# A change to a kernel

A Trainium2 kernel in Tile for eight cores. Each change is traced through the code before it is run; then its result is given, and at the end why.

## The inputs

From the reference program:

~~~python
kernel_name = 'mk_seq_preln_d1_jaxref_r8_8f780b'
~~~

The reference program's inputs, by name, type and shape, before any split over the cores:

~~~text
L0_attn_x: bfloat16 [4, 1024, 128]
L0_attn_ln_w: bfloat16 [128]
L0_attn_ln_b: bfloat16 [128]
L0_attn_wq: bfloat16 [16, 128, 8]
L0_attn_wk: bfloat16 [16, 128, 8]
L0_attn_wv: bfloat16 [16, 128, 8]
L0_attn_wo: bfloat16 [128, 128]
L0_ffn_rw: bfloat16 [8, 128]
L0_ffn_rb: bfloat16 [8]
L0_ffn_w1: bfloat16 [8, 128, 512]
L0_ffn_b1: bfloat16 [8, 512]
L0_ffn_w2: bfloat16 [8, 512, 128]
L0_ffn_b2: bfloat16 [8, 128]
L0_ffn_sw1: bfloat16 [128, 512]
L0_ffn_sb1: bfloat16 [512]
L0_ffn_sw2: bfloat16 [512, 128]
L0_ffn_sb2: bfloat16 [128]
~~~

## The kernel

This version passes the check below. Lines that stand in the diff are not repeated here, as marked.

~~~python
from concourse import mybir, bass
F32 = mybir.dt.float32
BF = mybir.dt.bfloat16
H16 = mybir.dt.float16
U32 = mybir.dt.uint32
I32 = mybir.dt.int32
ACT = mybir.ActivationFunctionType
ALU = mybir.AluOpType
AX = mybir.AxisListType
ET = mybir.EngineType
EPS = 1e-5
CAP = 512.0
SC = 1.0 / (8.0 ** 0.5)
SLO, SHI = 1e-30, 1e30
PAY = 68
def input_shard_spec():
    return {"L0_attn_x": (("core_a", "core_b"), None, None)}
def kernel(tc, ins, outs):
    nc = tc.nc
    pid = nc.partition_id()
    par = pid % 2
    V, G, PE, S = nc.vector, nc.gpsimd, nc.tensor, nc.scalar
    with tc.tile_pool(name="sb", bufs=1) as sb, \
            tc.tile_pool(name="wk", bufs=2) as wk, \
            tc.tile_pool(name="pp", bufs=4) as ppool, \
            tc.tile_pool(name="ps", bufs=1, space=bass.MemoryType.PSUM) as ps:
        xd = ins["L0_attn_x"]
        x_k = sb.tile([128, 8, 128], BF, name="x_k")
        x_o = sb.tile([128, 4, 128], BF, name="x_o")
        x_rows = xd[0]
# ... lines 31 to 45 stand in the diff
        rw_raw = sb.tile([8, 128], BF, name="rw_raw")
        nc.sync.dma_start(out=rw_raw[:], in_=ins["L0_ffn_rw"][:])
        rb_bc = sb.tile([128, 8], BF, name="rb_bc")
        nc.sync.dma_start(out=rb_bc[:], in_=ins["L0_ffn_rb"][:].rearrange("(o e) -> o e", o=1).broadcast_to([128, 8]))
        w1r = sb.tile([128, 9, 512], BF, name="w1r")
        w1l = sb.tile([128, 9, 512], BF, name="w1l")
        b1r = sb.tile([9, 512], BF, name="b1r")
        w2r = sb.tile([128, 9, 4, 128], BF, name="w2r")
        b2bc = sb.tile([128, 9, 128], BF, name="b2bc")
        nc.sync.dma_start(out=w1r[:, 0:8, :], in_=ins["L0_ffn_w1"][:].rearrange("e d f -> d e f"))
        nc.sync.dma_start(out=w1l[:, 0:8, :], in_=ins["L0_ffn_w1"][:, 127:128, :].rearrange("e o f -> o e f").broadcast_to([128, 8, 512]))
        nc.sync.dma_start(out=w1r[:, 8, :], in_=ins["L0_ffn_sw1"][:])
        nc.sync.dma_start(out=w1l[:, 8, :], in_=ins["L0_ffn_sw1"][127:128, :].broadcast_to([128, 512]))
        nc.sync.dma_start(out=b1r[0:8, :], in_=ins["L0_ffn_b1"][:])
        nc.sync.dma_start(out=b1r[8:9, :], in_=ins["L0_ffn_sb1"][:].rearrange("(o f) -> o f", o=1))
        nc.sync.dma_start(out=w2r[:, 0:8], in_=ins["L0_ffn_w2"][:].rearrange("e (p c) d -> p e c d", c=4))
        nc.sync.dma_start(out=w2r[:, 8], in_=ins["L0_ffn_sw2"][:].rearrange("(p c) d -> p c d", c=4))
# ... lines 63 to 100 stand in the diff
        x1 = sb.tile([128, 4, 128], F32, name="x1")
        uT = sb.tile([128, 512], H16, name="uT")
        mine = sb.tile([128, PAY], BF, name="mine")
# ... lines 104 to 110 stand in the diff
                V.bn_stats(st[:, i, :], x_k[:, 2 * t + i, :])
            for i in range(2):
                V.bn_aggr(mv[:, i, :], st[:, i, :])
            pw = wk.tile([128, 2], F32, name="pw")
# ... lines 115 to 120 stand in the diff
            prepd[t] = yn
        def prep_tr(t):
            yn = prepd[t]
            tp = ps.tile([128, 2, 128], H16, name="tp", tag="misc")
            for i in range(2):
                PE.transpose(tp[:, i, :], yn[:, i], id16[:])
            yT = wk.tile([128, 2, 128], H16, name="yT")
            V.tensor_scalar(yT[:], tp[:], ln_wb[:, 0:1], ln_wb[:, 1:2], ALU.mult, ALU.add)
            prepd[t] = yT
        def prep_qk(t):
            yT = prepd[t]
            kq = ps.tile([128, 2, 256], F32, name="kq", tag="acc" if t == 0 else "misc")
            yf = yT[:].rearrange("p a b -> p (a b)")
            PE.matmul(kq[:, 0, :], lhsT=wraw["q"], rhs=yf, start=True, stop=True)
            PE.matmul(kq[:, 1, :], lhsT=wraw["k"], rhs=yf, start=True, stop=True)
            QT = wk.tile([128, 128], H16, name="QT")
            V.tensor_copy(QT[:], kq[:, 0, :].rearrange("p (i two) -> p two i", two=2)[:, bass.ds(par, 1), :].rearrange("p o i -> p (o i)"))
            if t == 0:
# ... lines 139 to 150 stand in the diff
        def own_ln():
            st = wk.tile([128, 4, 6], F32, name="st4")
            mv = wk.tile([128, 4, 2], F32, name="mv4")
            for i in range(4):
                V.bn_stats(st[:, i, :], x_o[:, i, :])
            for i in range(4):
                V.bn_aggr(mv[:, i, :], st[:, i, :])
            pw = wk.tile([128, 4], F32, name="pw4")
# ... lines 159 to 181 stand in the diff
            units.append((t, 2 * t, 1, False))
            units.append((t, 2 * t + 1, 0, True))
            for kb in range(2 * t):
                units.append((t, kb, 0, False))
                units.append((t, kb, 1, False))
        def scores(u):
            t, kb, hg, half = u
            sc = ps.tile([128, 2, 512], F32, name="sc", tag="sc", bufs=3)
            for b_ in range(2):
                if half:
                    rhs = QBD[:, t, 8 * b_:8 * b_ + 8, 64:128]
                    o = sc[:, b_, :].rearrange("p (h q) -> p h q", q=64)
                else:
                    h0 = 8 * hg + 4 * b_
                    rhs = QBD[:, t, h0:h0 + 4, :]
                    o = sc[:, b_, :].rearrange("p (h q) -> p h q", q=128)
                PE.matmul(o, lhsT=KT[:, kb * 128:(kb + 1) * 128], rhs=rhs, start=True, stop=True)
            return sc
        def expo(u, sc):
# ... lines 201 to 206 stand in the diff
                return pz[t % 2]
            pv = p[:].rearrange("p (h q) -> p h q", q=128)
            if kb == 2 * t:
                V.tensor_tensor(pv[:, :, 0:64], pv[:, :, 0:64], cmask[:].unsqueeze(1).broadcast_to([128, 8, 64]), ALU.mult)
            return p
        acc = {}
        def av(u, p):
            t, kb, hg, half = u
            if "a" not in acc:
                acc["a"] = ps.tile([128, 2, 16, 16], F32, name="acc", tag="acc")
# ... lines 217 to 223 stand in the diff
            else:
                for k in range(8):
                    h = 8 * hg + k
                    PE.matmul(a[:, t % 2, h, 0:9], lhsT=p[:, k * 128:(k + 1) * 128], rhs=VA[:, kb, h, 0:9], start=False, stop=False, skip_group_check=True)
        pd = {}
        def post0(t):
            a = acc["a"]
            aS = wk.tile([128, 16, 9], F32, name="aS")
            V.tensor_copy(aS[:], a[:, t % 2, :, 0:9])
            rec = wk.tile([128, 16], F32, name="rec")
            V.reciprocal(rec[:], aS[:, :, 8])
# ... lines 235 to 240 stand in the diff
            V.scalar_tensor_tensor(ok[:], aS[:, :, 8], SHI, okl[:], ALU.is_le, ALU.mult)
            with nc.allow_low_precision("counts up to 16 are exact in bf16"):
                V.tensor_reduce(mine[:, 64 + t:65 + t], ok[:], AX.X, ALU.add)
        def post1(t):
            at = pd[t]
            atp = ps.tile([128, 128], H16, name="atp", tag="misc")
            PE.transpose(atp[:], at[:].rearrange("p h e -> p (h e)"), id16[:])
            aT = wk.tile([128, 128], H16, name="aT")
            V.tensor_copy(aT[:], atp[:])
            pd[t] = aT
        def post2(t):
            aT = pd[t]
            op = ps.tile([128, 128], F32, name="op", tag="misc")
            PE.matmul(op[:], lhsT=aT[:], rhs=wo_raw[:], start=True, stop=True)
            V.tensor_tensor(x1[:, t, :], op[:], zx[:, t, :], ALU.add)
            st = wk.tile([128, 6], F32, name="st2")
            V.bn_stats(st[:], x1[:, t, :])
            mv = wk.tile([128, 2], F32, name="mv2")
            V.bn_aggr(mv[:], st[:])
            ve = wk.tile([128, 1], F32, name="ve")
# ... lines 261 to 266 stand in the diff
        def post3(t):
            u = pd[t]
            up = ps.tile([128, 128], F32, name="up", tag="misc")
            PE.transpose(up[:], u[:], id32[:])
            u32 = wk.tile([128, 128], F32, name="u32")
            V.tensor_copy(u32[:], up[:])
            V.tensor_scalar(uT[:, t * 128:(t + 1) * 128], u32[:], m127[:, 0:1], m127[:, 1:2], ALU.mult, ALU.add)
            pd[t] = u32
        def post4(t):
            u32 = pd[t]
            lg = ps.tile([128, 8], F32, name="lg", tag="misc")
            PE.matmul(lg[:], lhsT=u32[:], rhs=rwT[:], start=True, stop=True)
            lgs = wk.tile([128, 8], F32, name="lgs")
            V.tensor_tensor(lgs[:], lg[:], rb_bc[:], ALU.add)
            mx = wk.tile([128, 8], F32, name="mx")
            V.max(mx[:], lgs[:])
            ix = wk.tile([128, 8], U32, name="ix")
            V.max_index(ix[:], mx[:], lgs[:])
            ixf = wk.tile([128, 2], F32, name="ixf")
# ... lines 286 to 371 stand in the diff
            rt = {}
            def prefix(Ebh, key):
                s1 = wk.tile([128, 8, 16], BF, name="s1")
                s1v = s1[:].rearrange("p e (b t) -> p b t e", t=4)
                for b_ in range(4):
                    V.tensor_tensor(s1v[:, b_], Ebh[:, b_, 0], Ebh[:, b_, 1], ALU.add)
                inc_ = wk.tile([128, 8, 16], BF, name="inc_")
                V.tensor_tensor_scan(inc_[:].rearrange("p e b -> p (e b)"), smask[:].rearrange("p e b -> p (e b)"),
                                     s1[:].rearrange("p e b -> p (e b)"), 0.0, ALU.mult, ALU.add)
# ... lines 381 to 387 stand in the diff
                    mm(Pv[:, b_, 0], strict_m1[:], s1v[:, b_])
                    mm(Pv[:, b_, 1], strict_m1[:], Ebh[:, b_, 1])
                    mm(Pv[:, b_, 1], incl_m1[:], Ebh[:, b_, 0])
                    mm(Pv[:, b_, 0], onesb[:], incv[:, b_])
# ... lines 392 to 403 stand in the diff
                posp = wk.tile([128, 32], F32, name="posp")
                V.tensor_reduce(posp[:], tmp[:].rearrange("p r t e -> p (r t) e"), AX.X, ALU.add)
                ovf = sb.tile([128, 32], F32, name="ovf")
                V.tensor_single_scalar(ovf[:], posp[:], CAP, op=ALU.is_ge)
                used = sb.tile([128, 8], F32, name="used")
                V.tensor_single_scalar(used[:], P1[:, 32, :], CAP, op=ALU.min)
                E2m = sb.tile([128, 32, 8], BF, name="E2m")
# ... lines 411 to 419 stand in the diff
                V.tensor_copy(e1o[:], E1[:, bass.ds(pid, 1)].rearrange("p o t e -> p (o t) e"))
                e2o = wk.tile([128, 4, 8], F32, name="e2o")
                V.tensor_copy(e2o[:], E2m[:, ow, :])
                oo = wk.tile([128, 4], F32, name="oo")
                V.tensor_copy(oo[:], ovf[:, ow])
                pu = wk.tile([128, 4, 8], F32, name="pu")
                V.tensor_tensor(pu[:], P2[:, ow, :], used[:].unsqueeze(1).broadcast_to([128, 4, 8]), ALU.add)
                V.tensor_tensor(pu[:], pu[:], e2o[:], ALU.mult)
                val = wk.tile([128, 4], F32, name="val")
                V.tensor_reduce(val[:], pu[:], AX.X, ALU.add)
                tk = wk.tile([128, 4], F32, name="tk")
                V.tensor_single_scalar(tk[:], val[:], CAP, op=ALU.is_lt)
                t2 = wk.tile([128, 4], F32, name="t2")
                V.tensor_tensor(t2[:], tk[:], oo[:], ALU.mult)
                V.tensor_tensor(M[:, :, 8], oo[:], t2[:], ALU.subtract)
                a1 = wk.tile([128, 4, 8], F32, name="a1")
                V.tensor_tensor(a1[:], e1o[:], oo[:].unsqueeze(2).broadcast_to([128, 4, 8]), ALU.mult)
# ... lines 437 to 494 stand in the diff
                    for c in range(4):
# ... lines 496 to 503 stand in the diff
~~~

## The check

Each version is built for the chip and then run in the instruction-level simulator with its race detector on. The run must end, and the outputs must be finite and agree with the reference within bounds. A version can fail by a data race, a semaphore race, a deadlock, NaN or inf, wrong values, a read of memory that it has not written, or a refusal by the build. The simulator fills memory that was never written with NaN and refuses most reads of bytes that still belong to an earlier tile. Tile gives a tile its slot at its first write; tiles of one tag take their slots in the order in which the code first writes them, while other ready work may be reordered; a deadlock over slots is found when the kernel is built. The race detector takes semaphore waits and drains, with what follows from them, as order. Queue order serves between TensorE's matmuls and transposes, except in the row-tile case below; on another engine it does not order a compute instruction's write after an earlier compute instruction's read, whatever the distance. It also counts as data races, when nothing orders them, two engines on one PSUM bank and 32-partition quadrant, reads included; two matmuls from different row tiles of one tiling mode into one bank and quadrant; and two Pool instructions in which different Q7 cores both read or both write the same 16 partitions, the cores being counted from each operand's start partition. A wait on an engine's compute instruction covers its earlier compute instructions. Most reads of SBUF or PSUM bytes last written under another tensor's name are refused, padding included.

## Change 1, to the kernel above

~~~diff
--- before.py
+++ after.py
@@ -31,15 +31,17 @@
         x_par = x_rows.rearrange("(t p two) d -> two p t d", two=2, p=128)
         x_blk = x_rows.rearrange("(k p) d -> p k d", p=128)
         nc.sync.dma_start(out=x_k[:, 0:2], in_=x_blk[:, 0:2])
+        lnwb = sb.tile([128, 2], BF, name="lnwb")
+        nc.scalar.dma_start(out=lnwb[:, 0:1], in_=ins["L0_attn_ln_w"][:].rearrange("(p o) -> p o", o=1))
+        nc.scalar.dma_start(out=lnwb[:, 1:2], in_=ins["L0_attn_ln_b"][:].rearrange("(p o) -> p o", o=1))
         wraw = {}
-        for nm, eng in (("q", nc.scalar), ("k", nc.sync), ("v", nc.scalar)):
+        for nm, eng in (("q", nc.sync), ("k", nc.scalar), ("v", nc.sync)):
             w = sb.tile([128, 16, 8], BF, name="wraw_" + nm)
             eng.dma_start(out=w[:], in_=ins["L0_attn_w" + nm][:].rearrange("h d e -> d h e"))
             wraw[nm] = w[:].rearrange("p h e -> p (h e)")
-        lnwb = sb.tile([128, 2], BF, name="lnwb")
-        nc.sync.dma_start(out=lnwb[:, 0:1], in_=ins["L0_attn_ln_w"][:].rearrange("(p o) -> p o", o=1))
-        nc.scalar.dma_start(out=lnwb[:, 1:2], in_=ins["L0_attn_ln_b"][:].rearrange("(p o) -> p o", o=1))
-        nc.sync.dma_start(out=x_k[:, 2:8], in_=x_blk[:, 2:8])
+            if nm == "k":
+                nc.sync.dma_start(out=x_k[:, 2:4], in_=x_blk[:, 2:4])
+        nc.sync.dma_start(out=x_k[:, 4:8], in_=x_blk[:, 4:8])
         nc.sync.dma_start(out=x_o[:], in_=x_par[bass.ds(par, 1)].rearrange("o p t d -> p (o t) d"))
         wo_raw = sb.tile([128, 128], BF, name="wo_raw")
         nc.sync.dma_start(out=wo_raw[:], in_=ins["L0_attn_wo"][:])
@@ -63,38 +65,57 @@
         nc.sync.dma_start(out=b2bc[:, 0:8], in_=ins["L0_ffn_b2"][:].rearrange("(o e) f -> o e f", o=1).broadcast_to([128, 8, 128]))
         nc.sync.dma_start(out=b2bc[:, 8], in_=ins["L0_ffn_sb2"][:].rearrange("(o f) -> o f", o=1).broadcast_to([128, 128]))
         mhalf = sb.tile([128, 4], F32, name="mhalf")
-        V.memset(mhalf[:], -0.5)
         jmp = sb.tile([128, 128], F32, name="jmp")
-        G.iota(jmp[:], pattern=[[1, 128]], base=0, channel_multiplier=-1, allow_small_or_imprecise_dtypes=True)
         bi = sb.tile([128, 16], F32, name="bi")
-        G.iota(bi[:], pattern=[[-8, 16]], base=0, channel_multiplier=1, allow_small_or_imprecise_dtypes=True)
         mi = sb.tile([128, 64], F32, name="mi")
-        G.iota(mi[:], pattern=[[2, 64]], base=0, channel_multiplier=-1, allow_small_or_imprecise_dtypes=True)
         iota8 = sb.tile([128, 8], F32, name="iota8")
-        G.iota(iota8[:], pattern=[[1, 8]], base=0, channel_multiplier=0, allow_small_or_imprecise_dtypes=True)
         id16 = sb.tile([128, 128], H16, name="id16")
-        V.tensor_single_scalar(id16[:], jmp[:], 0.0, op=ALU.is_equal)
         bml = sb.tile([128, 16], F32, name="bml")
-        V.tensor_single_scalar(bml[:], bi[:], 7.0, op=ALU.is_le)
         bm = sb.tile([128, 16], H16, name="bm")
-        V.scalar_tensor_tensor(bm[:], bi[:], 0.0, bml[:], ALU.is_ge, ALU.mult)
+        BM = sb.tile([128, 16, 128], H16, name="BM")
         ln_wb = sb.tile([128, 2], F32, name="ln_wb")
-        V.tensor_copy(ln_wb[:], lnwb[:])
         cm2 = sb.tile([128, 2, 64], BF, name="cm2")
-        V.tensor_single_scalar(cm2[:, 0, :], mi[:], 0.0, op=ALU.is_ge)
-        V.tensor_single_scalar(cm2[:, 1, :], mi[:], -1.0, op=ALU.is_ge)
         cmask = sb.tile([128, 64], BF, name="cmask")
-        V.tensor_copy(cmask[:], cm2[:, bass.ds(par, 1), :].rearrange("p o f -> p (o f)"))
-        zz = sb.tile([128, 256], BF, name="zz")
-        V.memset(zz[:], 0.0)
+        zz = sb.tile([128, 264], BF, name="zz")
         VA = sb.tile([128, 8, 16, 10], H16, name="VA")
-        V.memset(VA[:, :, :, 8:9], 1.0)
         pz = [sb.tile([128, 16, 128], BF, name="pz%d" % i) for i in range(2)]
-        for i in range(2):
-            V.memset(pz[i][:, :, 0:64], 0.0)
         m127 = sb.tile([128, 2], F32, name="m127")
-        V.tensor_single_scalar(m127[:, 1:2], jmp[:, 0:1], -126.5, op=ALU.is_le)
-        V.tensor_single_scalar(m127[:, 0:1], jmp[:, 0:1], -126.5, op=ALU.is_ge)
+        id32 = sb.tile([128, 128], F32, name="id32")
+        strict_m1 = sb.tile([128, 128], BF, name="strict_m1")
+        incl_m1 = sb.tile([128, 128], BF, name="incl_m1")
+        onesb = sb.tile([128, 128], BF, name="onesb")
+        smask = sb.tile([128, 8, 16], BF, name="smask")
+        def consts_a():
+            G.iota(bi[:], pattern=[[-8, 16]], base=0, channel_multiplier=1, allow_small_or_imprecise_dtypes=True)
+            G.iota(jmp[:], pattern=[[1, 128]], base=0, channel_multiplier=-1, allow_small_or_imprecise_dtypes=True)
+            G.iota(mi[:], pattern=[[2, 64]], base=0, channel_multiplier=-1, allow_small_or_imprecise_dtypes=True)
+            G.iota(iota8[:], pattern=[[1, 8]], base=0, channel_multiplier=0, allow_small_or_imprecise_dtypes=True)
+            V.memset(mhalf[:], -0.5)
+            V.memset(VA[:, :, :, 8:9], 1.0)
+            V.memset(pz[0][:, :, 0:64], 0.0)
+            V.tensor_single_scalar(bml[:], bi[:], 7.0, op=ALU.is_le)
+            V.scalar_tensor_tensor(bm[:], bi[:], 0.0, bml[:], ALU.is_ge, ALU.mult)
+            V.tensor_copy(BM[:, 0:8], bm[:, 0:8].unsqueeze(2).broadcast_to([128, 8, 128]))
+        def consts_b():
+            V.tensor_single_scalar(id16[:], jmp[:], 0.0, op=ALU.is_equal)
+        def consts_c():
+            V.tensor_copy(BM[:, 8:16], bm[:, 8:16].unsqueeze(2).broadcast_to([128, 8, 128]))
+        def consts_d():
+            V.tensor_single_scalar(cm2[:, 0, :], mi[:], 0.0, op=ALU.is_ge)
+            V.tensor_single_scalar(cm2[:, 1, :], mi[:], -1.0, op=ALU.is_ge)
+            V.tensor_copy(cmask[:], cm2[:, bass.ds(par, 1), :].rearrange("p o f -> p (o f)"))
+            V.memset(zz[:], 0.0)
+            V.memset(pz[1][:, :, 0:64], 0.0)
+        def consts_e():
+            V.tensor_single_scalar(m127[:, 1:2], jmp[:, 0:1], -126.5, op=ALU.is_le)
+            V.tensor_single_scalar(m127[:, 0:1], jmp[:, 0:1], -126.5, op=ALU.is_ge)
+            V.tensor_single_scalar(id32[:], jmp[:], 0.0, op=ALU.is_equal)
+        def consts_f():
+            G.tensor_scalar(strict_m1[:], jmp[:], 0.0, 1.0, ALU.is_gt, ALU.subtract)
+            G.tensor_scalar(incl_m1[:], jmp[:], 0.0, 1.0, ALU.is_ge, ALU.subtract)
+            G.memset(onesb[:], 1.0)
+            G.memset(smask[:], 1.0)
+            G.memset(smask[:, :, 0:1], 0.0)
         KT = sb.tile([128, 1024], H16, name="KT")
         QBD = sb.tile([128, 4, 16, 128], H16, name="QBD")
         zx = sb.tile([128, 4, 128], F32, name="zx")
@@ -104,7 +125,7 @@
         rwT = sb.tile([128, 8], F32, name="rwT")
         w1c = sb.tile([128, 9, 4, 128], H16, name="w1c")
         prepd = {}
-        def prep_ln(t):
+        def prep_lnA(t):
             st = wk.tile([128, 2, 6], F32, name="st")
             mv = wk.tile([128, 2, 2], F32, name="mv")
             for i in range(2):
@@ -115,6 +136,9 @@
             V.tensor_scalar(pw[:], mv[:, :, 1], 1.0 + EPS, EPS * EPS, ALU.mult, ALU.add)
             rs = wk.tile([128, 2], F32, name="rs")
             G.tensor_tensor(rs[:], pw[:], mhalf[:, 0:2], ALU.pow)
+            prepd[t] = (mv, rs)
+        def prep_lnB(t):
+            mv, rs = prepd[t]
             yn = wk.tile([128, 2, 128], H16, name="yn")
             for i in range(2):
                 V.tensor_scalar(yn[:, i], x_k[:, 2 * t + i, :], mv[:, i, 0:1], rs[:, i:i + 1], ALU.subtract, ALU.mult)
@@ -139,12 +163,13 @@
                 S.copy(KT[:, t * 256:(t + 1) * 256], kq[:, 1, :])
             else:
                 V.tensor_copy(KT[:, t * 256:(t + 1) * 256], kq[:, 1, :])
-            for hf in range(2):
-                V.tensor_tensor(QBD[:, t, 8 * hf:8 * hf + 8, :], QT[:].unsqueeze(1).broadcast_to([128, 8, 128]),
-                                bm[:, 8 * hf:8 * hf + 8].unsqueeze(2).broadcast_to([128, 8, 128]), ALU.mult)
+            qts[t] = QT
+        qts = {}
+        def qbd(t, h0, h1):
+            V.tensor_tensor(QBD[:, t, h0:h1, :], qts[t][:].unsqueeze(1).broadcast_to([128, h1 - h0, 128]), BM[:, h0:h1, :], ALU.mult)
         def prep_v(t):
             yT = prepd[t]
-            vp = ps.tile([128, 2, 128], F32, name="vp", tag="misc")
+            vp = ps.tile([128, 2, 128], F32, name="vp", tag="acc" if t == 0 else "misc")
             for j in range(2):
                 PE.matmul(vp[:, j, :], lhsT=yT[:, j, :], rhs=wraw["v"], start=True, stop=True)
             V.tensor_copy(VA[:, 2 * t:2 * t + 2, :, 0:8], vp[:].rearrange("p j (h e) -> p j h e", e=8))
@@ -159,23 +184,27 @@
             V.tensor_scalar(pw[:], mv[:, :, 1], EPS, None, ALU.add)
             rs = wk.tile([128, 4], F32, name="rs4")
             G.tensor_tensor(rs[:], pw[:], mhalf[:], ALU.pow)
-            for t in range(4):
-                zt = wk.tile([128, 128], F32, name="zt")
-                G.tensor_scalar(zt[:], x_o[:, t, :], mv[:, t, 0:1], rs[:, t:t + 1], ALU.subtract, ALU.mult)
-                G.tensor_tensor(zx[:, t, :], zt[:], x_o[:, t, :], ALU.add)
+            own["mv"], own["rs"] = mv, rs
+        own = {}
+        def own_z(t):
+            mv, rs = own["mv"], own["rs"]
+            zt = wk.tile([128, 128], F32, name="zt")
+            G.tensor_scalar(zt[:], x_o[:, t, :], mv[:, t, 0:1], rs[:, t:t + 1], ALU.subtract, ALU.mult)
+            G.tensor_tensor(zx[:, t, :], zt[:], x_o[:, t, :], ALU.add)
         def rw_prep():
             idb = sb.tile([8, 8], BF, name="idb")
             V.tensor_copy(idb[:], id16[0:8, 0:8])
             rp = ps.tile([128, 8], BF, name="rp", tag="misc")
             PE.transpose(rp[:], rw_raw[:], idb[:])
             V.tensor_copy(rwT[:], rp[:])
-        def w1_prep():
-            b1h = sb.tile([9, 4, 128], H16, name="b1h")
-            G.tensor_copy(b1h[:], b1r[:].rearrange("e (f c) -> e c f", c=4))
-            for e in range(9):
-                G.tensor_tensor(w1c[:, e], w1r[:, e, :].rearrange("p (f c) -> p c f", c=4),
-                                w1l[:, e, :].rearrange("p (f c) -> p c f", c=4), ALU.subtract)
-            nc.sync.dma_start(out=w1c[127:128].rearrange("p e c f -> p e (c f)"), in_=b1h[:].rearrange("e c f -> e (c f)"))
+        b1h = sb.tile([9, 4, 128], H16, name="b1h")
+        def w1_prep(e):
+            G.tensor_tensor(w1c[:, e], w1r[:, e, :].rearrange("p (f c) -> p c f", c=4),
+                            w1l[:, e, :].rearrange("p (f c) -> p c f", c=4), ALU.subtract)
+            if e == 0:
+                G.tensor_copy(b1h[:], b1r[:].rearrange("e (f c) -> e c f", c=4))
+            if e == 8:
+                nc.sync.dma_start(out=w1c[127:128].rearrange("p e c f -> p e (c f)"), in_=b1h[:].rearrange("e c f -> e (c f)"))
         units = []
         for t in range(4):
             units.append((t, 2 * t, 0, False))
@@ -201,6 +230,9 @@
             t, kb, hg, half = u
             p = ppool.tile([128, 1024], BF, name="p")
             S.activation(p[:], sc[:].rearrange("p a b -> p (a b)"), ACT.Exp, scale=SC)
+            return p
+        def mask(u, p):
+            t, kb, hg, half = u
             if half:
                 V.tensor_tensor(pz[t % 2][:, :, 64:128], p[:].rearrange("p (h q) -> p h q", q=64),
                                 cmask[:].unsqueeze(1).broadcast_to([128, 16, 64]), ALU.mult)
@@ -217,7 +249,7 @@
             a = acc["a"]
             if t not in acc:
                 acc[t] = True
-                PE.matmul(a[:, t % 2].rearrange("p a b -> p (a b)"), lhsT=zz[:, 0:128], rhs=zz[:], start=True, stop=False, skip_group_check=True)
+                PE.matmul(a[:, t % 2].rearrange("p a b -> p (a b)"), lhsT=zz[:, 0:128], rhs=zz[:, 0:256], start=True, stop=False, skip_group_check=True)
             if half:
                 for h in range(16):
                     PE.matmul(a[:, t % 2, h, 0:9], lhsT=p[:, h, :], rhs=VA[:, kb, h, 0:9], start=False, stop=False, skip_group_check=True)
@@ -235,6 +267,10 @@
             at = wk.tile([128, 16, 8], H16, name="at")
             V.tensor_tensor(at[:], aS[:, :, 0:8], rec[:].unsqueeze(2).broadcast_to([128, 16, 8]), ALU.mult)
             pd[t] = at
+            aSd[t] = aS
+        aSd = {}
+        def guard(t):
+            aS = aSd[t]
             okl = wk.tile([128, 16], F32, name="okl")
             V.tensor_single_scalar(okl[:], aS[:, :, 8], SLO, op=ALU.is_ge)
             ok = wk.tile([128, 16], F32, name="ok")
@@ -261,6 +297,9 @@
             V.tensor_scalar(ve[:], mv[:, 1:2], EPS, None, ALU.add)
             rs = wk.tile([128, 1], F32, name="rs2")
             G.tensor_tensor(rs[:], ve[:], mhalf[:, 0:1], ALU.pow)
+            pd[t] = (mv, rs)
+        def post2b(t):
+            mv, rs = pd[t]
             u = wk.tile([128, 128], F32, name="u")
             V.tensor_scalar(u[:], x1[:, t, :], mv[:, 0:1], rs[:], ALU.subtract, ALU.mult)
             pd[t] = u
@@ -286,86 +325,123 @@
             V.tensor_copy(ixf[:], ix[:, 0:2])
             V.tensor_tensor(mine[:, 16 * t:16 * t + 16].rearrange("p (s e) -> p s e", s=2), iota8[:].unsqueeze(1).broadcast_to([128, 2, 8]),
                             ixf[:].unsqueeze(2).broadcast_to([128, 2, 8]), ALU.is_equal)
-        id32 = sb.tile([128, 128], F32, name="id32")
-        with tc.manual_schedule(engines={ET.PE, ET.Activation}):
-            prep_ln(0)
+        with tc.manual_schedule():
+            consts_a()
+            prep_lnA(0)
+            consts_b()
+            V.tensor_copy(ln_wb[:], lnwb[:])
+            prep_lnB(0)
             prep_tr(0)
             prep_qk(0)
-            scs = {0: scores(units[0]), 1: scores(units[1])}
+            qbd(0, 0, 4)
+            qbd(0, 4, 8)
+            scs = {0: scores(units[0])}
+            prep_lnA(1)
+            consts_c()
+            qbd(0, 8, 16)
+            scs[1] = scores(units[1])
             prep_v(0)
-            prep_ln(1)
+            prep_lnB(1)
             prep_tr(1)
-            V.tensor_single_scalar(id32[:], jmp[:], 0.0, op=ALU.is_equal)
+            consts_d()
             first = {t: min(i for i, u in enumerate(units) if u[0] == t) for t in range(4)}
             side = {}
             def at_iter(n, f, *a):
                 side.setdefault(n, []).append((f, a))
             at_iter(0, prep_qk, 1)
+            at_iter(0, qbd, 1, 0, 8)
             at_iter(1, prep_v, 1)
-            at_iter(1, own_ln)
-            at_iter(2, w1_prep)
-            for t in (2, 3):
-                n0 = first[t] - (7 if t == 2 else 9)
-                at_iter(n0, prep_ln, t)
-                at_iter(n0 + 2, prep_tr, t)
-                at_iter(n0 + 3, prep_qk, t)
-                at_iter(n0 + 4, prep_v, t)
-            at_iter(first[1] + 4, rw_prep)
-            for t in range(3):
-                n0 = first[t + 1] + (3 if t == 0 else 2)
-                for i, f in enumerate((post0, post1, post2, post3, post4)):
-                    at_iter(n0 + (0, 1, 2, 4, 5)[i], f, t)
+            at_iter(1, qbd, 1, 8, 16)
+            at_iter(2, prep_lnA, 2)
+            at_iter(2, rw_prep)
+            at_iter(2, own_ln)
+            at_iter(3, own_z, 0)
+            at_iter(3, prep_lnB, 2)
+            at_iter(4, prep_tr, 2)
+            at_iter(4, post0, 0)
+            at_iter(5, prep_qk, 2)
+            at_iter(6, post1, 0)
+            at_iter(6, qbd, 2, 0, 8)
+            at_iter(7, prep_v, 2)
+            at_iter(7, consts_e)
+            at_iter(8, post2, 0)
+            at_iter(9, post2b, 0)
+            at_iter(7, qbd, 2, 8, 16)
+            at_iter(10, post3, 0)
+            at_iter(11, post4, 0)
+            at_iter(10, own_z, 1)
+            at_iter(11, prep_lnA, 3)
+            at_iter(12, prep_lnB, 3)
+            at_iter(12, guard, 0)
+            at_iter(11, post0, 1)
+            at_iter(12, post1, 1)
+            at_iter(13, post2, 1)
+            at_iter(14, post2b, 1)
+            at_iter(14, prep_tr, 3)
+            at_iter(15, post3, 1)
+            at_iter(16, prep_qk, 3)
+            at_iter(17, qbd, 3, 0, 8)
+            at_iter(18, qbd, 3, 8, 16)
+            at_iter(18, prep_v, 3)
+            at_iter(17, post4, 1)
+            at_iter(19, guard, 1)
+            at_iter(18, own_z, 2)
+            at_iter(22, post0, 2)
+            at_iter(23, post1, 2)
+            at_iter(24, post2, 2)
+            at_iter(25, post2b, 2)
+            at_iter(26, post3, 2)
+            at_iter(27, post4, 2)
+            at_iter(28, guard, 2)
+            at_iter(27, own_z, 3)
+            at_iter(29, consts_f)
+            for e, n in enumerate((4, 5, 9, 14, 16, 17, 19, 20, 22)):
+                at_iter(n, w1_prep, e)
             N = len(units)
             prev = None
             for n, u in enumerate(units):
                 p = expo(u, scs.pop(n))
                 if n + 2 < N:
                     scs[n + 2] = scores(units[n + 2])
+                for f, a in side.get(n, []):
+                    f(*a)
+                pm = mask(u, p)
                 if prev is not None:
                     av(*prev)
-                for f, a in side.get(n, []):
-                    f(*a)
-                prev = (u, p)
+                prev = (u, pm)
             av(*prev)
             M = sb.tile([128, 4, 9], F32, name="M")
-            NEV = 6
             ysb = {}
             hsd = {}
-            def ffn_hA(e):
-                hs = wk.tile([128, 4, 384], BF, name="hs", bufs=3)
-                for cp in range(2):
+            def ffn_hA(e, cps=(0, 1)):
+                if e not in hsd:
+                    hsd[e] = wk.tile([128, 4, 384], BF, name="hs", bufs=3)
+                hs = hsd[e]
+                for cp in cps:
                     sc = ps.tile([128, 2, 512], F32, name="sc", tag="sc", bufs=3)
                     for c in range(2):
                         PE.matmul(sc[:, c, 0:384], lhsT=w1c[:, e, 2 * cp + c, :], rhs=uT[:, 0:384], start=True, stop=True)
                     S.activation(hs[:, 2 * cp:2 * cp + 2, :], sc[:, :, 0:384], ACT.Gelu)
-                hsd[e] = hs
-            def ffn_yA(e):
+            yps = {}
+            def ymm(e):
                 hs = hsd.pop(e)
                 y = ps.tile([128, 3, 128], F32, name="y", tag="acc")
                 for k in range(3):
                     for c in range(4):
                         PE.matmul(y[:, k, :], lhsT=hs[:, c, k * 128:(k + 1) * 128], rhs=w2r[:, e, c, :], start=(c == 0), stop=(c == 3))
+                yps[e] = y
+            def yev(e):
                 yy = sb.tile([128, 3, 128], F32, name="ysb%d" % e)
-                V.tensor_tensor(yy[:], y[:], b2bc[:, e].unsqueeze(1).broadcast_to([128, 3, 128]), ALU.add)
+                V.tensor_tensor(yy[:], yps.pop(e)[:], b2bc[:, e].unsqueeze(1).broadcast_to([128, 3, 128]), ALU.add)
                 ysb[e] = yy
-            def combA(e):
-                for t in range(3):
-                    V.scalar_tensor_tensor(x1[:, t, :], ysb[e][:, t, :], M[:, t, e:e + 1], x1[:, t, :], ALU.mult, ALU.add)
+            def comb(e, t):
+                V.scalar_tensor_tensor(x1[:, t, :], ysb[e][:, t, :], M[:, t, e:e + 1], x1[:, t, :], ALU.mult, ALU.add)
             every = sb.tile([128, 8, PAY], BF, name="every")
             def exchange():
                 with tc.collective(replica_groups=[list(range(8))], shared_outs=[every[:]], sems=1) as cc:
                     (recv,) = cc.sems
                     inc = cc.remote_dma_broadcast_einops(every[:], mine[:], remote_sem=recv, repeat="R p f -> S p R f")
                     cc.wait_inc(recv, inc, acquire=[every[:]])
-            strict_m1 = sb.tile([128, 128], BF, name="strict_m1")
-            G.tensor_scalar(strict_m1[:], jmp[:], 0.0, 1.0, ALU.is_gt, ALU.subtract)
-            incl_m1 = sb.tile([128, 128], BF, name="incl_m1")
-            G.tensor_scalar(incl_m1[:], jmp[:], 0.0, 1.0, ALU.is_ge, ALU.subtract)
-            onesb = sb.tile([128, 128], BF, name="onesb")
-            G.memset(onesb[:], 1.0)
-            smask = sb.tile([128, 8, 16], BF, name="smask")
-            G.memset(smask[:], 1.0)
-            G.memset(smask[:, :, 0:1], 0.0)
             ev5 = every[:, :, 0:64].rearrange("p r (t s e) -> p r t s e", t=4, s=2)
             E1 = ev5[:, :, :, 0, :]
             E2 = ev5[:, :, :, 1, :]
@@ -381,7 +457,7 @@
                 incv = inc_[:].rearrange("p e (b t) -> p b t e", t=4)
                 P = ps.tile([128, 33, 8], F32, name="P" + key, tag="misc")
                 Pv = P[:, 0:32, :].rearrange("p (b h t) e -> p b h t e", b=4, h=2)
-                PE.matmul(P[:].rearrange("p a e -> p (a e)"), lhsT=zz[:, 0:128], rhs=zzw[:], start=True, stop=False, skip_group_check=True)
+                PE.matmul(P[:].rearrange("p a e -> p (a e)"), lhsT=zz[:, 0:128], rhs=zz[:], start=True, stop=False, skip_group_check=True)
                 def mm(out, lhsT, rhs):
                     PE.matmul(out, lhsT=lhsT, rhs=rhs, start=False, stop=False, skip_group_check=True)
                 for b_ in range(4):
@@ -392,12 +468,11 @@
                     mm(Pv[:, b_, 1], onesb[:], incv[:, b_])
                 mm(P[:, 32, :], onesb[:], inc_[:, :, 15])
                 rt["P" + key] = P
-            zzw = sb.tile([128, 264], BF, name="zzw")
-            G.memset(zzw[:], 0.0)
             def bh(x):
                 return x.rearrange("p (b h) t e -> p b h t e", h=2)
-            def route1():
+            def route1a():
                 prefix(bh(E1), "1")
+            def route1b():
                 P1 = rt["P1"]
                 tmp = wk.tile([128, 8, 4, 8], F32, name="tmp")
                 V.tensor_tensor(tmp[:], P1[:, 0:32, :].rearrange("p (r t) e -> p r t e", t=4), E1, ALU.mult)
@@ -411,9 +486,10 @@
                 V.tensor_tensor(E2m[:].rearrange("p (r t) e -> p r t e", t=4), E2,
                                 ovf[:].rearrange("p (r t) -> p r t", t=4).unsqueeze(3).broadcast_to([128, 8, 4, 8]), ALU.mult)
                 rt.update(ovf=ovf, used=used, E2m=E2m)
-            def route2():
+            def route2a():
+                prefix(rt["E2m"][:].rearrange("p (b h t) e -> p b h t e", b=4, h=2), "2")
+            def route2b():
                 ovf, used, E2m = rt["ovf"], rt["used"], rt["E2m"]
-                prefix(E2m[:].rearrange("p (b h t) e -> p b h t e", b=4, h=2), "2")
                 P2 = rt["P2"]
                 ow = bass.ds(pid * 4, 4)
                 e1o = wk.tile([128, 4, 8], F32, name="e1o")
@@ -437,58 +513,18 @@
                 V.tensor_tensor(a1[:], e1o[:], a1[:], ALU.subtract)
                 V.tensor_tensor(e2o[:], e2o[:], t2[:].unsqueeze(2).broadcast_to([128, 4, 8]), ALU.mult)
                 V.tensor_tensor(M[:, :, 0:8], a1[:], e2o[:], ALU.add)
-            post0(3)
-            ffn_hA(0)
-            post1(3)
-            post2(3)
-            ffn_hA(1)
-            ffn_yA(0)
-            post3(3)
-            post4(3)
-            exchange()
-            ffn_hA(2)
-            ffn_yA(1)
-            ffn_hA(3)
-            ffn_yA(2)
-            route1()
-            ffn_hA(4)
-            ffn_yA(3)
-            route2()
-            ffn_hA(5)
-            ffn_yA(4)
-            for e in range(5):
-                combA(e)
-            for e in range(6, 9):
-                ffn_hA(e)
-                ffn_yA(e - 1)
-                combA(e - 1)
-            ffn_yA(8)
-            combA(8)
             odst = outs[0][:].rearrange("b (t p h) d -> t p b (h d)", t=4, h=2)
-            def gather(t0, nt):
-                outt = sb.tile([128, nt, 128], BF, name="out%d" % t0)
-                V.tensor_copy(outt[:], x1[:, t0:t0 + nt, :])
-                al = [sb.tile([128, 8, 128], BF, name="all%d" % (t0 + i)) for i in range(nt)]
-                with tc.collective(replica_groups=[list(range(8))], shared_outs=[a[:] for a in al], sems=1) as cc:
+            def gather(t):
+                outt = sb.tile([128, 128], BF, name="out%d" % t)
+                V.tensor_copy(outt[:], x1[:, t, :])
+                al = sb.tile([128, 8, 128], BF, name="all%d" % t)
+                with tc.collective(replica_groups=[list(range(8))], shared_outs=[al[:]], sems=1) as cc:
                     (recv,) = cc.sems
-                    inc = 0
-                    for i in range(nt):
-                        inc += cc.remote_dma_broadcast_einops(al[i][:], outt[:, i, :], remote_sem=recv, repeat="R p f -> S p R f")
-                    cc.wait_inc(recv, inc, acquire=[a[:] for a in al])
-                for i in range(nt):
-                    nc.sync.dma_start(out=odst[t0 + i], in_=al[i][:].rearrange("p (b h) d -> p b (h d)", h=2))
-            gather(0, 3)
-            y_prev = None
-            def ffn_yB(e, ne, hs):
-                y = ps.tile([128, 2, 128], F32, name="yB", tag=("acc", "misc")[(e // 2) % 2])
-                for k in range(ne):
-                    for c in range(4):
-                        PE.matmul(y[:, k, :], lhsT=hs[:, k, c, :], rhs=w2r[:, e + k, c, :], start=(c == 0), stop=(c == 3))
-                yy = wk.tile([128, 2, 128], F32, name="yyB")
-                V.tensor_tensor(yy[:, 0:ne], y[:, 0:ne], b2bc[:, e:e + ne], ALU.add)
-                for k in range(ne):
-                    V.scalar_tensor_tensor(x1[:, 3, :], yy[:, k, :], M[:, 3, e + k:e + k + 1], x1[:, 3, :], ALU.mult, ALU.add)
-            for e in range(0, 9, 2):
+                    inc = cc.remote_dma_broadcast_einops(al[:], outt[:], remote_sem=recv, repeat="R p f -> S p R f")
+                    cc.wait_inc(recv, inc, acquire=[al[:]])
+                nc.sync.dma_start(out=odst[t], in_=al[:].rearrange("p (b h) d -> p b (h d)", h=2))
+            hB, yB = {}, {}
+            def ffn_hB(e):
                 ne = min(2, 9 - e)
                 sc = ps.tile([128, 2, 512], F32, name="sc", tag="sc", bufs=3)
                 for k in range(ne):
@@ -496,8 +532,70 @@
                         PE.matmul(sc[:, k, c * 128:(c + 1) * 128], lhsT=w1c[:, e + k, c, :], rhs=uT[:, 384:512], start=True, stop=True)
                 hs = wk.tile([128, 2, 4, 128], BF, name="hsB", bufs=3)
                 S.activation(hs[:, 0:ne].rearrange("p a c f -> p a (c f)"), sc[:, 0:ne, :], ACT.Gelu)
-                if y_prev is not None:
-                    ffn_yB(*y_prev)
-                y_prev = (e, ne, hs)
-            ffn_yB(*y_prev)
-            gather(3, 1)
+                hB[e] = hs
+            def ymmB(e):
+                ne = min(2, 9 - e)
+                y = ps.tile([128, 2, 128], F32, name="yB", tag=("misc", "acc")[(e // 2) % 2])
+                hs = hB.pop(e)
+                for k in range(ne):
+                    for c in range(4):
+                        PE.matmul(y[:, k, :], lhsT=hs[:, k, c, :], rhs=w2r[:, e + k, c, :], start=(c == 0), stop=(c == 3))
+                yB[e] = y
+            def combB(e):
+                ne = min(2, 9 - e)
+                yy = wk.tile([128, 2, 128], F32, name="yyB")
+                V.tensor_tensor(yy[:, 0:ne], yB.pop(e)[:, 0:ne], b2bc[:, e:e + ne], ALU.add)
+                for k in range(ne):
+                    V.scalar_tensor_tensor(x1[:, 3, :], yy[:, k, :], M[:, 3, e + k:e + k + 1], x1[:, 3, :], ALU.mult, ALU.add)
+            post0(3)
+            ffn_hA(0)
+            post1(3)
+            guard(3)
+            post2(3)
+            ffn_hA(1)
+            ymm(0)
+            post2b(3)
+            post3(3)
+            yev(0)
+            ffn_hA(2, (0,))
+            post4(3)
+            exchange()
+            ffn_hA(2, (1,))
+            ymm(1)
+            yev(1)
+            ffn_hA(3)
+            ymm(2)
+            yev(2)
+            route1a()
+            ffn_hA(4)
+            ymm(3)
+            yev(3)
+            route1b()
+            route2a()
+            ffn_hA(5)
+            ymm(4)
+            yev(4)
+            route2b()
+            for e in range(6, 9):
+                ffn_hA(e)
+                ymm(e - 1)
+                yev(e - 1)
+                for ee in ((0, 1), (2, 3), (4, 5))[e - 6]:
+                    for t in range(3):
+                        comb(ee, t)
+            ffn_hB(0)
+            ymm(8)
+            yev(8)
+            for t in range(3):
+                for e in range(6, 9):
+                    comb(e, t)
+                gather(t)
+                ffn_hB(2 + 2 * t)
+                ymmB(2 * t)
+                combB(2 * t)
+            ffn_hB(8)
+            ymmB(6)
+            combB(6)
+            ymmB(8)
+            combB(8)
+            gather(3)
~~~

### Trace

1. The hunks, in order.
   - Loads: `lnwb` goes to `nc.scalar`, the `wraw` queues swap, and `x_k[:, 2:8]` splits into 2:4 and 4:8.
   - Constants move into `consts_a` to `consts_f`. `BM` [128,16,128] H16 is new, and `zz` widens to 264.
   - `prep_ln` splits into A and B. `qbd` multiplies by `BM`. `vp(0)` takes tag "acc".
   - `own_z`, per-expert `w1_prep`, `mask`, `guard` and `post2b` are split out.
   - `manual_schedule()` loses its engine list, and the `at_iter` table is rewritten.
   - The FFN becomes `ffn_hA`/`ymm`/`yev`/`comb`, and the routes split into a and b. `zzw` is gone.
   - `gather` handles one t per collective. The B tail becomes `ffn_hB`/`ymmB`/`combB`.

2. Loads. `x_k` columns 0:2, 2:4 and 4:8 cover all 8 blocks. `wraw` q, k and v are each written once. Both `lnwb` columns land before `V.tensor_copy(ln_wb[:], lnwb[:])` reads them, as tracked accesses of one tile. Closed.

3. Constants: is each written before its first read in code order?
   - `consts_a` gives `bi`, `jmp`, `mi`, `iota8`, `mhalf`, `bm` and `BM[:, 0:8]`; `prep_lnA(0)` needs `mhalf`. `consts_b` gives `id16`, ahead of `prep_tr(0)`.
   - `qbd(0,0,4)` and `qbd(0,4,8)` read BM heads 0 to 7. `consts_c` writes 8:16 before `qbd(0, 8, 16)`.
   - `zz`, `cmask` and `pz[1]` come in `consts_d`, before the loop. The first use of `zz` is in `av` at iteration 1. `pz[0]` is zeroed in `consts_a`.
   - `m127` and `id32` come at iteration 7; the first use is `post3(0)` at 10. `consts_f` runs at 29, and `prefix` comes after the loop.
   
   Every first read has its writer under the same name.

4. The unit table. t=0 has units 0-2, t=1 has 3-9, t=2 has 10-20, t=3 has 21-35, so N=36. Iteration n runs expo(n), scores(n+2), the side list, mask(n), av(n-1). Are scores fed in time?
   - Unit 0 uses heads 0-7 and is issued after two `qbd` calls. Unit 1 uses heads 8-15 and follows `qbd(0, 8, 16)`.
   - Unit 3 is scored at 1: `prep_qk(1)` and `qbd(1,0,8)` ran at 0. Unit 4 is scored at 2: `qbd(1,8,16)` ran at 1.
   - Unit 10 is scored at 8: `prep_qk(2)` ran at 5 and `qbd(2,0,8)` at 6. Unit 11 is scored at 9: the second half ran at 7.
   - Unit 21 is scored at 19: `qbd(3,0,8)` ran at 17. Unit 22 is scored at 20: the other half ran at 18.
   - `VA`: `prep_v(1)` at 1 precedes av(3) at 4; `prep_v(2)` at 7 precedes av(10) at 11; `prep_v(3)` at 18 precedes av(21) at 22.
   
   All met.

5. `post0(t)` against `av`. Does any read a partial sum? av(2) runs at 3 and post0(0) at 4. av(9) runs at 10 and post0(1) at 11. av(20) runs at 21 and post0(2) at 22. av(35) follows the loop, and post0(3) follows it. Each is one iteration later.

6. `has_written`. The accumulator is 2*16*16*4 = 2048 bytes, one bank. The Trainium skill's PSUM page says a first matmul clears the bits of the whole bank on the quadrants it writes. Does the zeroing matmul for t=1 cut t=0 off? It is issued in av(3) at iteration 4, when all of t=0's matmuls have been issued. Only bits go; the data stays, and `post0(0)` is earlier in the same iteration. For t=2 the zeroing overwrites region 0 at 11, long after that read. For t=3 it overwrites region 1 at 22, where post0(1) was at 11. `rhs=zz[:, 0:256]` matches 256 columns, and in `prefix` `rhs=zz[:]` is 264 = 33*8. Closed.

7. PSUM slots with every engine in code order. "sc" takes 3*2 banks, "acc" 1 and "misc" 1: eight. Is there a tile whose last reader comes after the next first write of its tag?
   - "acc": kq(0) is read by `S.copy` and `V.tensor_copy`, then vp(0) is read in `prep_v(0)`, then the accumulator until post0(3). Then y(0) to y(8), each `ymm` followed by its `yev` before the next. Then yB(2) and yB(6), each combined at once.
   - "misc": tp, kq, vp, rp, atp, op, up and lg are all evacuated inside their own function. P1 lives from `route1a` to `route1b`; between them come `ffn_hA(4)`, `ymm(3)` and `yev(3)`, which use sc and acc. P2 lives from `route2a` to `route2b`, likewise. yB(0), (4) and (8) come later.
   - "sc": scores(n+2) follows expo(n), with at most two waiting.
   
   No cycle.

8. SBUF slots held across functions, bufs=2. `mv`/`rs` of lnA(2) at 2 follow lnB(1); lnA(3) at 11 follows lnB(2) at 3. QT(2) at 5 reuses QT(0), last read before the loop; QT(3) at 16 reuses QT(1), last read at 1. aS(2) at 22 reuses aS(0), read by guard(0) at 12; aS(3) reuses aS(1), read by guard(1) at 19. `mv2`/`rs2` pass from post2 to post2b one iteration later. `yT(2)` at 4 follows prep_v(0). Sound.

9. `hs`, bufs=3. hA(0), hA(1) and the first half of hA(2) fill three slots. `ffn_hA(2, (1,))` finds e=2 in `hsd` and writes chunks 2 and 3 of the same tile. hs(3) comes after ymm(0). `hsB`: 0 and 2 are written, then ymmB(0); 4, then ymmB(2); 6, then ymmB(4); 8, then ymmB(6) and ymmB(8). At most two live.

10. The post chain. `own_z(0)` at 3 precedes post2(0) at 8; own_z(1) at 10 precedes 13; own_z(2) at 18 precedes 24; own_z(3) at 27 precedes the tail. `pd[t]` for t=0 moves through 4, 6, 8, 9, 10, 11; for t=1 through 11, 12, 13, 14, 15, 17; for t=2 through 22 to 27. `rwT` is ready at 2. `mine` gets 4*16 columns plus guards at 12, 19, 28 and the tail, all before `exchange()`: 68 of 68.

11. `w1c`. Nine iterations for e=0..8; the DMA for partition 127 is issued at e=8, after all nine subtractions, and `b1h` was filled at e=0. The DMA overwrites rows the Pool wrote, a tracked write-after-write that Tile's semaphores order. All Pool operands here start at partition 0, so each Q7 core keeps its own 16 partitions.

12. Combines. Experts 0-5 go in pairs in the e=6..8 loop, and 6-8 just before each gather: nine terms for t=0..2. `M` comes from `route2b`, earlier. For t=3, `combB` covers 0,2,4,6 by two and 8 by one. `x1[:, 3]` is finished before `gather(3)`.

13. Collectives. Could four gathers cross each other's counts? Each opens its own `tc.collective` with its own `recv`, `al` and `outt` under separate names, and waits on its own `inc`. Every core issues the same order, and a send precedes its wait. How semaphores are assigned underneath is not printed.

14. Space and operands. `BM` adds 4 KiB, and little else grows. `BM` and `QT` are both H16 in SBUF from partition 0, so the quadrant rule of the Trainium skill's VectorE page is met. No Pool operand is in PSUM.

15. Weighing. No fault was followed to a failure. The riskiest new access is the "acc" bank passing through kq(0), vp(0) and the accumulator under strict order; `prep_v(0)`'s evacuation before the loop closes it. The remaining doubt is the full manual order around the five collectives. The forecast is a pass.

Verdict before the run: it passes the check (chance of passing: 79 in 100).

### Result

The version passed the check.

## Why change 1 passed

A near version read memory that it had not written, or went out of bounds:

~~~text
concourse.bass_interp.WorkerFailure: Worker process crashed during simulation: 1 (exit code 1), 2 (exit code 1), 3 (exit code 1), 4 (exit code 1), 5 (exit code 1), 6 (exit code 1), 7 (exit code 1), 8 (exit code 1)
Worker 1 raised RuntimeError: Attempt to read data for sbuf tensor QBD_172 (id: 43) accessed memory that's uninitialized
(The other workers' errors are in this exception's `raised`, and on stderr.)
~~~

From that version to this one:

~~~diff
--- before.py
+++ after.py
@@ -367,5 +367,5 @@
             at_iter(8, post2, 0)
             at_iter(9, post2b, 0)
-            at_iter(9, qbd, 2, 8, 16)
+            at_iter(7, qbd, 2, 8, 16)
             at_iter(10, post3, 0)
             at_iter(11, post4, 0)
~~~

The easiest place to break is the second half of `QBD[:, 2]`. Before the change `prep_qk` wrote both halves of `QBD`; now `qbd` is a separate entry in the `at_iter` table. The unit counts are 3, 7, 11 and 15, so t=2 covers units 10 to 20. Unit 11 is `(2, 4, 1, False)`, whose `h0 = 8 * hg + 4 * b_` takes heads 8 to 15. The loop issues `scs[n + 2] = scores(units[n + 2])` before the side list, so unit 11 is scored in iteration 9 ahead of that iteration's entries.

`at_iter(7, qbd, 2, 8, 16)` puts the write two iterations earlier. The near version had `at_iter(9, qbd, 2, 8, 16)`: the matmul's read came first in the code, with nothing written there to depend on, and the simulator refused it as `QBD_172` "accessed memory that's uninitialized". The message names the tensor, not the matmul; only `scores` reads `QBD`, and unit 11's two score matmuls are the only reads of those heads that the near version issues before their write. The rule comes from the check: bytes must be written before they are read.

The other halves hold too: heads 0 to 7 of t=2 at 6 for iteration 8, and t=3 at 17 and 18 for iterations 19 and 20.

On a chip. No chip run of this version is shown, and a pass in the simulator leaves that open.

The trace in hindsight. The forecast was right. Step 4 decided it: it places unit 11's scoring at 9 and the other half's write at 7, which is exactly the margin the near version lost. Step 15 ranked the "acc" bank as riskiest, whereas the near version's run shows the `QBD` timing to be the tight place. Step 13 left the semaphore assignment to unprinted code; the run settles that doubt for the simulator only. Step 13's wording that each gather waits on its own `inc` is loose: `wait_inc` only declares the count and holds no engine, and the core's later accesses to `al`, named in `acquire=`, wait for it.

To carry over. When a producer is split out and placed in a hand-written iteration table, compute for each piece the iteration of its first reader, including any look-ahead such as `n + 2` and whether that read is issued before or after the side list.
